# A change to a kernel

A Trainium2 kernel in raw Bass. Each change is traced through the code before it is run; then its result is given, and at the end why.

## The inputs

From the reference program:

~~~python
kernel_name = 'mk_adaln_attn_ffn_d1_seqx_r4_6756a5'
~~~

The reference program's inputs, by name, type and shape:

~~~text
x: float32 [64, 64, 512]
itok_B_0_7: int32 [64]
fside_8xS_0: float32 [8, 64]
itok_B_1_198: int32 [64]
L0_cond_weights: float32 [8, 64, 64]
L0_attn_Wq: float32 [512, 512]
L0_attn_Wk: float32 [512, 512]
L0_attn_Wv: float32 [512, 512]
L0_attn_Wo: float32 [512, 512]
L0_cond2_weights: float32 [200, 64, 64]
L0_ffn_w_up: float32 [1024, 512]
L0_ffn_w_down: float32 [512, 1024]
~~~

## The kernel

This version passes the check below. Parts that the changes do not touch are left out, as marked.

~~~python
from contextlib import ExitStack
import concourse.bass as bass
from concourse import mybir
ALU = mybir.AluOpType
ACT = mybir.ActivationFunctionType
AX = mybir.AxisListType
F32 = mybir.dt.float32
F32R = mybir.dt.float32r
BF16 = mybir.dt.bfloat16
I32 = mybir.dt.int32
RADD = bass.bass_isa.ReduceOp.add
P = 128
B, T, D = 64, 64, 512
H, DH = 16, 32
FF = 1024
NPAIR = B // 2
KC = D // P
FC = FF // P
HC = P // DH
GT = 2 * P
AHEAD = 4
MAGIC = 12582912.0
QB = 127.0
EPS = 1e-5
N_CST = H * T + P + P + HC
HALF = 2048
def adaln_attn_ffn(nc, x, idx1, bias_table, idx2, w1, wqT, wkT, wvT, woT, w2, upT, downT, cst, out):
    ctx = ExitStack()
    with ctx:
        def sb(name, shape, dt=F32):
            return ctx.enter_context(nc.sbuf_tensor(name, shape, dt))
        def sem(name):
            return ctx.enter_context(nc.semaphore(name))
        names = ["wk", "wq", "wv", "wo"]
        w_hi = {n: sb(f"{n}_hi", [P, KC, D], F32R) for n in names}
        w_lo = {n: sb(f"{n}_lo", [P, KC, D], F32R) for n in names}
        up_w = sb("up_w", [P, KC, FF], BF16)
        down_w = sb("down_w", [P, FC, D], BF16)
        cst_sb = sb("cst_sb", [P, N_CST])
# ... lines 40 to 86 left out
        ps01, ps23, ps45, ps67 = [ctx.enter_context(nc.psum_tensor(f"bank{i}{i + 1}", [P, 1024], F32)) for i in (0, 2, 4, 6)]
        bank = [ps[:, n * 512:n * 512 + 512] for ps in (ps01, ps23, ps45, ps67) for n in range(2)]
# ... lines 89 to 127 left out
        s_scale = sem("s_scale")
        s_down = sem("s_down")
        a_hhi = sem("a_hhi")
        a_qk = sem("a_qk")
        a_v = sem("a_v")
        a_exp = sem("a_exp")
        a_pt = sem("a_pt")
# ... lines 135 to 148 left out
        d_olo = sem("d_olo")
        d_x1 = sem("d_x1")
        d_colmax1 = sem("d_colmax1")
        d_max1 = sem("d_max1")
# ... lines 153 to 161 left out
        d_fly = sem("d_fly")
        d_colmax = sem("d_colmax")
        d_max2 = sem("d_max2")
        d_lim2 = sem("d_lim2")
        d_inv2 = sem("d_inv2")
        d_scale2 = sem("d_scale2")
        d_back2 = sem("d_back2")
        d_scaled = sem("d_scaled")
        d_round2 = sem("d_round2")
        d_q2t = sem("d_q2t")
        d_g = sem("d_g")
        d_out = sem("d_out")
        d_hlo1 = sem("d_hlo1")
        p_hlo = sem("p_hlo")
        p_pn = sem("p_pn")
        p_g = sem("p_g")
        p_glo = sem("p_glo")
        DOWN, WO, QK0, QK1, VAL, QK2, QK3 = range(7)
        N_STEP = NPAIR + 3
        N_JOBS = 2 * KC
        LAST_JOB = 4 * (NPAIR - 2)
        def pair(p):
            return 0 <= p < NPAIR
        def jobs_done(c, n):
            return N_JOBS + min(4 * c + n + 1, LAST_JOB)
        def next_group(c):
            return 4 * c < LAST_JOB
        def ring(c, n):
            return bank[2 + (7 * c + n) % 2]
        def cond_out(ps):
            return ps[:, :].rearrange("p (e n) -> p e n", e=2)[:, :, 0:KC * T].rearrange("p e (m t) -> p e m t", m=KC)
        def h_out(c):
            return cond_out((ps67, ps45)[c % 2] if c < AHEAD else ps01)
        pv_out = ps67[:, :].rearrange("p (b n) -> p b n", b=2)[:, :, 0:2 * P].rearrange("p b (a t) -> p b a t", a=KC // 2)
        def by_bank(t):
            return t.rearrange("p (a b) t -> p b a t", b=2)
        def by_batch(t):
            return t.rearrange("p m (e t) -> p e m t", e=2)
        def ffn_stage(n, half):
            return (late[:, :], hid[:].rearrange("p a b c -> p (a b c)"))[half]
        def ffn_half(n, half):
            return (up_w, down_w)[n][:].rearrange("p a b -> p (a b)")[:, half * HALF:(half + 1) * HALF]
        def butterflies(eng, src, dst, st, done):
            w = 1 << st
            sv = src.rearrange("p (a two w) t -> p a two w t", two=2, w=w)
            dv = dst.rearrange("p (a two w) t -> p a two w t", two=2, w=w)
            for n, op in enumerate((ALU.add, ALU.subtract)):
                eng.tensor_tensor(dv[:, :, n], sv[:, :, 0], sv[:, :, 1], op).then_inc(done, 1)
        def flat(t):
            return t[:].rearrange(("p a b -> p (a b)", "p a b c -> p (a b c)", "p a b c d -> p (a b c d)")[len(t.shape) - 3])
        STAGES = {"wk": [(k_bd, 0, KC)], "wq": [(s, 0, KC)], "wv": [(v_kd, 0, KC)], "wo": [(x1, 0, 2), (gT, 2, 3), (gT2, 3, 4)]}
        def part(w, k0, k1):
            return w[:, k0:k1, :].rearrange("p a b -> p (a b)")
        JOBS = [("wk", m) for m in range(KC)] + [("wq", m) for m in range(KC)]
        block = ctx.enter_context(nc.Block())
        def load_x(eng, p, sl):
            eng.dma_start(x_in[:, sl, :], x[bass.ds(p * P, P), :]).then_inc(s_cin1[sl], 16)
        def first_index(eng, p):
            return [eng.value_load(idx_sb[0:1, bass.ds(p * 2 + e, 1)], min_val=0, max_val=w1.shape[0] - 1) for e in range(2)]
# ... lines 221 to 231 left out
        def _(sp):
            sp.dma_start(idx_sb[0:1, 0:B], idx1.rearrange("(a n) -> a n", a=1)).then_inc(s_idx1, 16)
            sp.dma_start(idx_sb[0:1, B:2 * B], idx2.rearrange("(a n) -> a n", a=1)).then_inc(s_idx2, 16)
            def load_cond1(c, free):
                index = first_index(sp, c)
                sp.wait_ge(d_h, free)
                load_x(sp, c, c % 2)
                load_w1_bias(sp, c % 2, index)
            def load_cond2(c):
                sl = c % 2
                sp.dma_start(x_res[:, sl, :], x[bass.ds(c * P, P), :]).then_inc(s_cin2[sl], 16)
                for e in range(2):
                    b = sp.value_load(idx_sb[0:1, bass.ds(c * 2 + (e + B), 1)], min_val=0, max_val=w2.shape[0] - 1)
                    r = slice(e * T, e * T + T)
                    sp.dma_start(w2_in[r, sl, :], w2[bass.ds(b, 1)].rearrange("a c d -> (a c) d")).then_inc(s_cin2[sl], 16)
            load_x(sp, 0, 0)
            load_x(sp, 1, 1)
            sp.wait_ge(s_idx1, 16)
            load_w1_bias(sp, 0, first_index(sp, 0))
            sp.wait_ge(s_cin1[0], 80)
            sp.wait_ge(s_cin1[1], 80)
            sp.dma_start(cst_sb[:, H * T:], cst[:, H * T:]).then_inc(s_cst, 16)
            sp.dma_start(flat(pT), cst[:, 0:H * T]).then_inc(s_alibi, 16)
            for c in range(2, 6):
                load_cond1(c, c - 1)
            sp.wait_ge(s_idx2, 16)
            for c in range(2):
                load_cond2(c)
            for half in range(2):
                sp.wait_ge(s_fclip, half + 1)
                load_ffn_weight(sp, 1, half)
            for c in range(N_STEP):
                if pair(c + 6):
                    load_cond1(c + 6, c + 5)
                if pair(c - 3):
                    sp.wait_ge(d_out, c - 2)
                    sp.dma_start(out[bass.ds((c - 3) * P, P), :], out_sb[:, (c - 3) % 2, :]).then_inc(s_stored[(c - 3) % 2], 16)
                if c >= 1 and pair(c + 1):
                    sp.wait_ge(s_g, c)
                    load_cond2(c + 1)
            sp.wait_ge(s_stored[0], 16 * (NPAIR // 2))
            sp.wait_ge(s_stored[1], 16 * (NPAIR // 2))
        @block.tensor
        def _(pe):
# ... lines 276 to 283 left out
            def cond1(c):
                condition(h_out(c), x_in[:, c % 2, :], w1_in[:, c % 2, :]).then_inc(s_h, 1)
            def split_product(dst, lhs, rhs):
                parts = [(0, 0), (0, 1), (1, 0)]
                for k in range(KC):
                    for n, (a, b) in enumerate(parts):
                        mm = pe.matmul(dst, lhs(a, k), rhs(b, k), start=(k == 0 and n == 0),
                                       stop=(k == KC - 1 and n == 2))
                return mm
            def qk_job(group, job, dst):
                name, m = JOBS[job]
                w, h = (w_hi[name], w_lo[name]), (h_hi, h_lo)
                split_product(dst[:, 0:GT], lambda a, k: w[a][:, k, m * P:(m + 1) * P],
                              lambda b, k: h[b][:, group % 2, k, :]).then_inc(s_qk, 1)
            def keep_clock(n, bf, dst=bank[0]):
                for _ in range(n):
                    pe.matmul(dst, bf[:, 0:P], bf[:, 0:512], start=True, stop=True)
            def scores(c):
                pe.wait_ge(a_qk, N_JOBS + 8 * (c // 2))
                pe.wait_ge(a_kbd, c + 1)
                for m in range(KC):
                    for r in range(2):
                        rows = slice(r * T, r * T + T)
                        for e in range(2):
                            t0 = (c % 2) * P + e * T
                            dst = bank[r][e * T:e * T + T, :].rearrange("q (a h b k) -> q a b h k", a=2, h=2, b=2)
                            mm = pe.matmul(dst[:, m // 2, m % 2], qT[rows, (c // 2) % 2, m, t0:t0 + T],
                                           k_bd[rows, c % 2, m, :, e * T:e * T + T], start=True, stop=True)
                        if m == KC - 1:
                            mm.then_inc(s_s, 1)
            def qk(c, n):
                job = 4 * c + n
                if job % N_JOBS == 0:
                    pe.wait_ge(p_hlo, c + 4)
                if n == 0 and c >= 3:
                    pe.wait_ge(d_out, c - 2)
                elif n == 0 and c >= 1:
                    pe.wait_ge(a_qk, jobs_done(c - 1, 2))
                elif n == 0:
                    pe.wait_ge(a_v, 1)
                if n == 1 and c >= 1:
                    pe.wait_ge(d_x1, c)
                if n == 2:
                    pe.wait_ge(a_qk, jobs_done(c, 1))
                if n == 3:
                    pe.wait_ge(a_qk, jobs_done(c, 0))
                    pe.wait_ge(a_v, c + 1)
                qk_job(1 + job // N_JOBS, job % N_JOBS, ring(c, (QK0, QK1, QK2, QK3)[n]))
            def v_product(c):
                if c == 0:
                    pe.wait_ge(s_wlo, 3)
                elif next_group(c):
                    pe.wait_ge(a_qk, jobs_done(c, 0))
                else:
                    pe.wait_ge(d_out, c - 2)
                w, h = (w_hi["wv"], w_lo["wv"]), (h_hi, h_lo)
                t = slice((c % 2) * P, (c % 2) * P + P)
                split_product(ring(c, VAL), lambda a, k: h[a][:, (c // 2) % 2, k, t],
                              lambda b, k: w[b][:, k, :]).then_inc(s_v, 1)
            def w_total(n):
                pe.wait_ge(s_cst, 16)
                pe.wait_ge(s_fsum, 3 * n + 1)
                pe.matmul(ps_total, wsum[:, n, 5:6].broadcast_to([P, P]), had[:, 0:1], start=True, stop=True).then_inc(s_ftotal, 1)
            def turn_p(c, r):
                if r == 0 and pair(c + AHEAD):
                    pe.wait_ge(d_h, c + AHEAD + 1)
                pe.wait_ge(p_pn, 2 * c + r + 1)
                for m in range(KC):
                    j = 8 * r + 2 * m
                    mm = pe.transpose(bank[r][:, m * P:(m + 1) * P],
                                      s[:, c % 2, j:j + 2, :].rearrange("p h k -> p (h k)"), ident)
                mm.then_inc(s_pt, 1)
            def pv(c):
                if c >= 1:
                    pe.wait_ge(a_y, c)
                pe.wait_ge(a_pt, 2 * c + 2)
                for a in range(KC // 2):
                    for e in range(2):
                        n = a * P + e * T
                        for j in range(HC):
                            d = slice(j * DH, j * DH + DH)
                            for b in range(2):
                                rows = slice(b * T, b * T + T)
                                mm = pe.matmul(bank[6 + b][d, n:n + T], v_kd[rows, c % 4, e, a, d],
                                               pT[rows, j // 2, 2 * a + j % 2, e * T:e * T + T], start=True, stop=True)
                mm.then_inc(s_pv, 1)
            def o_product(c):
                if c == 0:
                    pe.wait_ge(s_wlo, 4)
                pe.wait_ge(d_olo, c + 1)
                if next_group(c):
                    pe.wait_ge(a_qk, jobs_done(c, 3))
                else:
                    pe.wait_ge(a_v, c + 1)
                w, o = (w_hi["wo"], w_lo["wo"]), (oT_hi, oT_lo)
                split_product(ring(c + 1, WO), lambda a, k: o[a][:, k, :],
                              lambda b, k: w[b][:, k, :]).then_inc(s_wo, 1)
            def cond2(c):
                pe.wait_ge(d_x1, c + 1)
                condition(cond_out(ps67), x1[:, c % 2, :], w2_in[:, c % 2, :]).then_inc(s_g, 1)
            def hadamard1(f):
                if f == 0:
                    pe.wait_ge(d_hadr, 1)
                pe.wait_ge(a_ghi, f + 1)
                pe.wait_ge(p_glo, f + 1)
                for part in (g_hi, g_lo):
                    mm = pe.matmul(bank[6], had_r[:, :], part[:].rearrange("p a b -> p (a b)"),
                                   start=part is g_hi, stop=part is g_lo)
                mm.then_inc(s_f1, 1)
            def turn_max1(f):
                pe.wait_ge(d_colmax1, f + 1)
                pe.transpose(ps_max1, y_max[:, :], ident).then_inc(s_maxt1, 1)
            def spread_scale1(f):
                pe.wait_ge(d_scale1, f + 1)
                pe.matmul(ps_scale1, sc1[:, f % 2, 3:4].broadcast_to([P, P]), ident, start=True, stop=True).then_inc(s_scale1, 1)
            def up(f, half):
                if half == 0:
                    pe.wait_ge(d_q1t, f + 1)
                if f == 0:
                    pe.wait_ge(s_fready, 2)
                for m in range(4 * half, 4 * half + 4):
                    for k in range(KC):
                        mm = pe.matmul(ps45[:, m * P:(m + 1) * P], up_w[:, k, m * P:(m + 1) * P], q1T[:, k, :],
                                       start=(k == 0), stop=(k == KC - 1))
                mm.then_inc(s_up, 1)
            def hadamard2(f, half):
                if f == 0:
                    pe.wait_ge(d_hadr, 1)
                pe.wait_ge(d_sqlo, 2 * f + half + 1)
                for part in (sq_hi, sq_lo):
                    mm = pe.matmul(bank[4 + half], had_r[:, :], part[:, 4 * half:4 * half + 4, :].rearrange("p a b -> p (a b)"),
                                   start=part is sq_hi, stop=part is sq_lo)
                mm.then_inc(s_f2, 1)
            def turn_max(f):
                pe.wait_ge(d_colmax, f + 1)
                pe.transpose(ps_max, hid_max[:, :], ident).then_inc(s_maxt, 1)
            def spread_scale(f):
                pe.wait_ge(d_scale2, f + 1)
                pe.matmul(ps_scale, sc2[:, f % 2, 4:5].broadcast_to([P, P]), ident, start=True, stop=True).then_inc(s_scale, 1)
            def down(f):
                if f == 0:
                    pe.wait_ge(s_fready, 4)
                pe.wait_ge(d_q2t, f + 1)
                if next_group(f + 2):
                    pe.wait_ge(a_qk, jobs_done(f + 2, 2))
                elif pair(f + 1):
                    pe.wait_ge(d_x1, f + 2)
                else:
                    pe.wait_ge(d_out, f - 1)
                for k in range(FC):
                    mm = pe.matmul(ring(f + 3, DOWN), q2T[:, k, :], down_w[:, k, :], start=(k == 0), stop=(k == FC - 1))
                mm.then_inc(s_down, 1)
            pe.wait_ge(s_zero, 1)
            keep_clock(27, zeros)
            def first_cond1(c):
                pe.wait_ge(s_cin1[c % 2], 80 * (c // 2 + 1))
                cond1(c)
            def next_cond1(c):
                pe.wait_ge(s_cin1[c % 2], (c // 2 + 3) * 80)
                pe.wait_ge(d_h, c + AHEAD)
                pe.wait_ge(d_alibi, 2 * c + 2)
                cond1(c + AHEAD)
            def first_job():
                for n, (w, h) in enumerate(((w_hi, h_hi), (w_lo, h_hi), (w_hi, h_lo))):
# ... lines 448 to 450 left out
                    for k in range(KC):
                        mm = pe.matmul(bank[2][:, 0:GT], w["wk"][:, k, 0:P], h[:, 0, k, :], start=(n == 0 and k == 0),
                                       stop=(n == 2 and k == KC - 1))
                mm.then_inc(s_qk, 1)
            first_cond1(0)
            first_cond1(1)
            keep_clock(7, zeros, bank[3])
            pe.wait_ge(s_wlo, 1)
            pe.wait_ge(a_hhi, 2)
            first_job()
            for job in range(1, 8):
                if job % KC == 0:
                    pe.wait_ge(s_wlo, job // KC + 1)
                if job >= 2:
                    pe.wait_ge(a_qk, job - 1)
                qk_job(0, job, bank[2 + job % 2])
                if job >= 6:
                    first_cond1(job - 4)
            for c in range(N_STEP):
                if pair(c):
                    scores(c)
                if c == 0:
                    w_total(0)
                    v_product(0)
                if pair(c - 2):
                    up(c - 2, 0)
                    up(c - 2, 1)
                if c == NPAIR + 2:
                    keep_clock(10, up_w[:, 0, :])
                if pair(c - 3):
                    down(c - 3)
                if c == NPAIR + 1:
                    keep_clock(6, up_w[:, 0, :])
                if c == 1:
                    qk(1, 0)
                if pair(c - 1):
                    o_product(c - 1)
                if pair(c - 2):
                    hadamard2(c - 2, 0)
                    hadamard2(c - 2, 1)
                if c == 1:
                    qk(1, 1)
                if pair(c - 1):
                    cond2(c - 1)
                if next_group(c) and c != 1:
                    qk(c, 0)
                    qk(c, 1)
                if pair(c + AHEAD):
                    next_cond1(c)
                if pair(c) and c > 0:
                    v_product(c)
                if c == 1:
                    w_total(1)
                if c == NPAIR:
                    keep_clock(12, up_w[:, 0, :])
                if c == NPAIR + 1:
                    keep_clock(22, up_w[:, 0, :])
                if pair(c - 2):
                    turn_max(c - 2)
                if pair(c - 1):
                    hadamard1(c - 1)
                if next_group(c):
                    qk(c, 2)
                if c == NPAIR:
                    keep_clock(6, up_w[:, 0, :])
                if pair(c - 1):
                    turn_max1(c - 1)
                if pair(c):
                    turn_p(c, 0)
                if c >= NPAIR:
                    keep_clock(5, up_w[:, 0, :])
                if pair(c - 2):
                    spread_scale(c - 2)
                if pair(c):
                    turn_p(c, 1)
                if next_group(c):
                    qk(c, 3)
                if pair(c - 1):
                    spread_scale1(c - 1)
                if pair(c):
                    pv(c)
        @block.scalar
        def _(act):
            def load_w(name, src):
                rows = src.rearrange("(k p) n -> p k n", p=P)
                for t, k0, k1 in STAGES[name]:
                    act.dma_start(flat(t).rearrange("p (k n) -> p k n", k=k1 - k0), rows[:, k0:k1, :]).then_inc(s_wraw[name], 16)
            def split_w(name):
                act.wait_ge(s_wraw[name], 16 * len(STAGES[name]))
                for t, k0, k1 in STAGES[name]:
                    ins = act.activation(part(w_hi[name], k0, k1), flat(t), ACT.Copy)
                ins.then_inc(a_whi, 1)
            def copy_hi(c):
                act.wait_ge(d_h, c + 1)
                act.activation(h_hi[:, (c // 2) % 2, :, (c % 2) * P:(c % 2) * P + P], h_sum[:, c % 2],
                               ACT.Copy).then_inc(a_hhi, 1)
            def copy_qk(count, group, job, src):
                act.wait_ge(s_qk, count)
                name, m = JOBS[job]
                act.activation((kT if name == "wk" else qT)[:, group % 2, m, :], src[:, 0:GT], ACT.Copy).then_inc(a_qk, 1)
            def copy_next_qk(c, n):
                job = 4 * c + n
                copy_qk(N_JOBS + job + 1, 1 + job // N_JOBS, job % N_JOBS, ring(c, (QK0, QK1, QK2, QK3)[n]))
            def copy_v(c):
                act.wait_ge(s_v, c + 1)
                blocks = ring(c, VAL).rearrange("t (a b n) -> t a b n", b=2, n=P)
                for e in range(2):
                    for b in range(2):
                        ins = act.activation(v_kd[b * T:b * T + T, c % 4, e], blocks[e * T:e * T + T, :, b, :], ACT.Copy)
                ins.then_inc(a_v, 1)
            def spread_k(c):
                act.wait_ge(a_qk, N_JOBS * (c // 2) + KC)
                t = slice((c % 2) * P, (c % 2) * P + P)
                for h in range(2):
                    ins = act.activation(k_bd[:, c % 2, :, h, :], kT[:, (c // 2) % 2, :, t], ACT.Copy, scale=slot_mask[:, h:h + 1])
                ins.then_inc(a_kbd, 1)
            def exp(c, half):
                act.wait_ge(d_max, 2 * c + half + 1)
                for j in range(8 * half, 8 * half + 8):
                    ins = act.activation(s[:, c % 2, j, :], s[:, c % 2, j, :], ACT.Exp, bias=srow[:, 0, j:j + 1], scale=-1.0,
                                         accum_out=srow[:, 1, j:j + 1])
                ins.then_inc(a_exp, 1)
            def copy_pt(c, r):
                act.wait_ge(s_pt, 2 * c + r + 1)
                act.activation(pT[:, r].rearrange("p a b -> p (a b)"), bank[r], ACT.Copy).then_inc(a_pt, 1)
# ... lines 576 to 578 left out
            def copy_g(c):
                act.wait_ge(s_g, c + 1)
                if c >= 1:
                    act.wait_ge(d_q1, c)
                act.activation(by_batch(gT[:]), cond_out(ps67), ACT.Copy).then_inc(a_g, 1)
            def split_g(f):
                if f == NPAIR - 1:
                    act.wait_ge(d_g, 4)
                else:
                    act.wait_ge(p_g, 4 * f + 4)
                if f >= 1:
                    act.wait_ge(s_f1, f)
                act.activation(g_hi[:], gT[:], ACT.Copy).then_inc(a_ghi, 1)
            def copy_y(f):
                act.wait_ge(s_f1, f + 1)
                act.activation(gT[:].rearrange("p a b -> p (a b)"), bank[6], ACT.Copy).then_inc(a_y, 1)
# ... lines 595 to 602 left out
            def square_hi(f, half):
                act.wait_ge(a_sq, 2 * f + half + 1)
                act.activation(half_of(sq_hi, half), half_of(sq, half), ACT.Copy).then_inc(a_sqhi, 1)
            def copy_odd(f, half):
                act.wait_ge(s_f2, 2 * f + half + 1)
                odd = ps_f2[:, 4 * half:4 * half + 4].rearrange("p (a two) t -> p a two t", two=2)[:, :, 1]
                act.activation(hid_odd[:, 2 * half:2 * half + 2, :], odd, ACT.Copy).then_inc(a_odd, 1)
            def w_abs_sum(n, half):
                act.wait_ge(s_fraw[half], 16 * (n + 1))
                act.activation(ffn_half(n, half), ffn_stage(n, half), ACT.Abs, accum_out=wsum[:, n, half:half + 1]).then_inc(a_fsum, 1)
            def w_round(n, half):
                act.wait_ge(s_fsum, 3 * n + 3)
                st = ffn_stage(n, half)
                act.activation(st, st, ACT.Copy, bias=MAGIC, scale=wsum[:, n, 4:5]).then_inc(a_fround, 1)
# ... lines 617 to 629 left out
            copy_qk(1, 0, 0, bank[2])
            load_ffn_weight(act, 0, 1)
            load_w("wo", woT)
            split_w("wv")
            for job in range(1, 4):
                copy_qk(job + 1, 0, job, bank[2 + job % 2])
            act.wait_ge(s_mask, 1)
            act.wait_ge(s_wlo, 1)
            spread_k(0)
            for job in range(4, 8):
                copy_qk(job + 1, 0, job, bank[2 + job % 2])
                if job == 6:
                    copy_hi(2)
            copy_hi(3)
            w_round(0, 0)
            w_round(0, 1)
            for c in range(N_STEP):
                if pair(c + 1):
                    spread_k(c + 1)
                if c == 2:
                    act.wait_ge(s_fclip, 3)
                if pair(c - 2):
                    relu(c - 2, 0)
                    square(c - 2, 0)
                    relu(c - 2, 1)
                    square_hi(c - 2, 0)
                    square(c - 2, 1)
                    square_hi(c - 2, 1)
                if c == 1:
                    w_abs_sum(1, 0)
                if pair(c):
                    exp(c, 0)
                if pair(c - 2):
                    copy_odd(c - 2, 0)
                    copy_odd(c - 2, 1)
                if c == 0:
                    act.wait_ge(s_wlo, 3)
                    copy_v(0)
                if c == 1:
                    copy_next_qk(1, 0)
                    copy_next_qk(1, 1)
                if pair(c - 1):
                    copy_g(c - 1)
                if next_group(c) and c != 1:
                    copy_next_qk(c, 0)
                if pair(c):
                    exp(c, 1)
                if c == 1:
                    w_abs_sum(1, 1)
                if next_group(c) and c != 1:
                    copy_next_qk(c, 1)
                if pair(c - 1):
                    split_g(c - 1)
                if pair(c) and c > 0:
                    copy_v(c)
                if c == 1:
                    w_round(1, 0)
                if pair(c - 1):
                    copy_y(c - 1)
                if pair(c + AHEAD):
                    copy_hi(c + AHEAD)
                if pair(c):
                    copy_pt(c, 0)
                    copy_pt(c, 1)
                if next_group(c):
                    copy_next_qk(c, 2)
                    copy_next_qk(c, 3)
                if pair(c):
                    copy_o(c)
                if c == 1:
                    w_round(1, 1)
        @block.vector
        def _(dve):
            dve.memset(zeros[:, 0:4 * P], 0.0).then_inc(s_zero, 1)
            def hi_part(name):
                dve.wait_ge(s_wraw[name], 16 * len(STAGES[name]))
                for t, k0, k1 in STAGES[name]:
                    dve.tensor_copy(part(w_hi[name], k0, k1), flat(t)).then_inc(d_whi, 1)
            def lo_part(name, hi_done, count):
# ... lines 709 to 712 left out
            def w_abs_sum(n, half):
                dve.wait_ge(s_fraw[half], 16 * (n + 1))
                dve.tensor_reduce(wsum[:, n, half:half + 1], ffn_stage(n, half), AX.X, ALU.add,
                                  apply_absolute_value=True).then_inc(d_fsum, 1)
            def add_bias(c):
                dve.wait_ge(s_h, c + 1)
                b = bias_in[:, c % 2, :].rearrange("p (e t) -> p e t", e=2).unsqueeze(2).broadcast_to([P, 2, KC, T])
                dve.tensor_tensor(by_batch(h_sum[:, c % 2]), h_out(c), b, ALU.add).then_inc(d_h, 1)
            def w_total(n):
                dve.wait_ge((d_fsum, a_fsum)[n], 2)
                dve.tensor_tensor(wsum[:, n, 5:6], wsum[:, n, 0:1], wsum[:, n, 1:2], ALU.add).then_inc(s_fsum, 1)
            def w_scale(n):
                dve.wait_ge(s_ftotal, n + 1)
                dve.tensor_scalar(wsum[:, n, 3:4], ps_total, 1.0 / (D * FF), EPS, ALU.mult, ALU.max).then_inc(s_fsum, 1)
                dve.wait_ge(s_fsum, 3 * n + 2)
                dve.reciprocal(wsum[:, n, 4:5], wsum[:, n, 3:4]).then_inc(s_fsum, 1)
            def clip_low(n, half):
                dve.wait_ge(a_fround, 2 * n + half + 1)
                dve.tensor_scalar(ffn_half(n, half), ffn_stage(n, half), MAGIC, -1.0, ALU.subtract, ALU.max).then_inc(s_fclip, 1)
# ... lines 732 to 736 left out
            def add_alibi(c, half):
                hs = slice(8 * half, 8 * half + 8)
                dve.wait_ge(s_s, 2 * c + half + 1)
                dve.scalar_tensor_tensor(s[:, c % 2, hs, :].rearrange("p h k -> p (h k)"), bank[half], -DH ** -0.5,
                                         alibi[:, hs, :].rearrange("p h k -> p (h k)"), ALU.mult, ALU.subtract).then_inc(d_alibi, 1)
            def row_max(c, half):
                hs = slice(8 * half, 8 * half + 8)
                dve.wait_ge(d_alibi, 2 * c + half + 1)
                dve.tensor_reduce(srow[:, 0, hs], s[:, c % 2, hs, :], AX.X, ALU.min).then_inc(d_max, 1)
            def exp_recip(c, half):
                hs = slice(8 * half, 8 * half + 8)
                dve.wait_ge(a_exp, 2 * c + half + 1)
                dve.reciprocal(srow[:, 2, hs], srow[:, 1, hs]).then_inc(d_recip, 1)
# ... lines 750 to 752 left out
            def add_x(c):
                dve.wait_ge(s_wo, c + 1)
                dve.wait_ge(s_cin2[c % 2], (c - c % 2) * 24 + 48)
                if c >= 2:
                    dve.wait_ge(d_out, c - 1)
                dve.tensor_tensor(x1[:, c % 2, :], ring(c + 1, WO), x_res[:, c % 2, :], ALU.add).then_inc(d_x1, 1)
            def col_max1(f):
                dve.wait_ge(a_y, f + 1)
                dve.tensor_reduce(y_max[:, :], gT[:].rearrange("p m t -> p t m"), AX.X, ALU.max,
                                  apply_absolute_value=True).then_inc(d_colmax1, 1)
            def max1(f):
                dve.wait_ge(s_maxt1, f + 1)
                dve.tensor_reduce(sc1[:, f % 2, 0:1], ps_max1, AX.X, ALU.max).then_inc(d_max1, 1)
            def limit1(f):
                dve.wait_ge(d_max1, f + 1)
                dve.tensor_scalar(sc1[:, f % 2, 1:2], sc1[:, f % 2, 0:1], D ** -0.5, EPS, ALU.mult, ALU.max).then_inc(d_lim1, 1)
            def invert1(f):
                dve.wait_ge(d_lim1, f + 1)
                dve.reciprocal(sc1[:, f % 2, 2:3], sc1[:, f % 2, 1:2]).then_inc(d_inv1, 1)
            def scale1(f):
                dve.wait_ge(d_inv1, f + 1)
                dve.tensor_scalar(sc1[:, f % 2, 3:4], sc1[:, f % 2, 2:3], QB, D ** -0.5, ALU.mult, ALU.mult).then_inc(d_scale1, 1)
            def back1(f):
                dve.tensor_scalar(sc1[:, f % 2, 4:5], sc1[:, f % 2, 1:2], wsum[:, 0, 3:4], 1.0 / QB, ALU.mult, ALU.mult).then_inc(d_back1, 1)
            def fold1(f):
                dve.wait_ge(d_back1, f + 1)
                dve.tensor_scalar(sc2[:, f % 2, 1:2], sc1[:, f % 2, 4:5], sc1[:, f % 2, 4:5], FF ** -0.5,
                                  ALU.mult, ALU.mult).then_inc(d_fold1, 1)
            def apply_scale1(f):
                dve.wait_ge(s_scale1, f + 1)
                dve.wait_ge(a_y, f + 1)
                dve.tensor_tensor(gT[:], gT[:], ps_scale1.unsqueeze(1).broadcast_to([P, KC, P]), ALU.mult).then_inc(d_scaled1, 1)
            def round1(f):
                dve.wait_ge(d_scaled1, f + 1)
                dve.tensor_scalar(q1[:], gT[:], MAGIC, MAGIC, ALU.add, ALU.subtract).then_inc(d_q1, 1)
            def clip1(f):
                dve.wait_ge(d_q1, f + 1)
                dve.tensor_scalar(q1T[:], q1[:], QB, -QB, ALU.min, ALU.max).then_inc(d_q1t, 1)
            def square_lo(f, half):
                dve.wait_ge(a_sqhi, 2 * f + half + 1)
                ms = slice(4 * half, 4 * half + 4)
                dve.tensor_tensor(sq_lo[:, ms, :], sq[:, ms, :], sq_hi[:, ms, :].bitcast(F32),
                                  ALU.subtract).then_inc(d_sqlo, 1)
            def fly0(f, half):
                dve.wait_ge(a_odd, 2 * f + half + 1)
                ms = slice(4 * half, 4 * half + 4)
                even = ps_f2[:, ms].rearrange("p (a two) t -> p a two t", two=2)[:, :, 0]
                dst = hid[:, 0, ms].rearrange("p (a two) t -> p a two t", two=2)
                for n, op in enumerate((ALU.add, ALU.subtract)):
                    dve.tensor_tensor(dst[:, :, n], even, hid_odd[:, 2 * half:2 * half + 2, :], op).then_inc(d_fly, 1)
            def fly1(f):
                dve.wait_ge(d_fly, 8 * f + 4)
                butterflies(dve, hid[:, 0], hid[:, 1], 1, d_fly)
            def fly2(f):
                dve.wait_ge(d_fly, 8 * f + 6)
                butterflies(dve, hid[:, 1], hid[:, 0], 2, d_fly)
            def col_max(f):
                dve.wait_ge(d_fly, 8 * f + 8)
                dve.tensor_reduce(hid_max[:, :], hid[:, 0].rearrange("p m t -> p t m"), AX.X, ALU.max,
                                  apply_absolute_value=True).then_inc(d_colmax, 1)
            def max2(f):
                dve.wait_ge(s_maxt, f + 1)
                dve.tensor_reduce(sc2[:, f % 2, 0:1], ps_max, AX.X, ALU.max).then_inc(d_max2, 1)
            def limit2(f):
                dve.wait_ge(d_fold1, f + 1)
                dve.wait_ge(d_max2, f + 1)
                dve.tensor_scalar(sc2[:, f % 2, 2:3], sc2[:, f % 2, 0:1], sc2[:, f % 2, 1:2], EPS, ALU.mult, ALU.max).then_inc(d_lim2, 1)
            def invert2(f):
                dve.wait_ge(d_lim2, f + 1)
                dve.reciprocal(sc2[:, f % 2, 3:4], sc2[:, f % 2, 2:3]).then_inc(d_inv2, 1)
            def scale2(f):
                dve.wait_ge(d_inv2, f + 1)
                dve.tensor_scalar(sc2[:, f % 2, 4:5], sc2[:, f % 2, 3:4], sc2[:, f % 2, 1:2], QB, ALU.mult, ALU.mult).then_inc(d_scale2, 1)
            def back2(f):
                dve.tensor_scalar(sc2[:, f % 2, 5:6], sc2[:, f % 2, 2:3], wsum[:, 1, 3:4], 1.0 / QB, ALU.mult, ALU.mult).then_inc(d_back2, 1)
            def apply_scale2(f):
                dve.wait_ge(s_scale, f + 1)
                dve.tensor_tensor(hid[:, 1], hid[:, 0], ps_scale.unsqueeze(1).broadcast_to([P, FC, P]), ALU.mult).then_inc(d_scaled, 1)
            def round2(f):
                dve.wait_ge(d_scaled, f + 1)
                dve.tensor_scalar(q2, hid[:, 1], MAGIC, MAGIC, ALU.add, ALU.subtract).then_inc(d_round2, 1)
            def clip2(f):
                dve.wait_ge(d_round2, f + 1)
                dve.tensor_scalar(q2T[:], q2, QB, -QB, ALU.min, ALU.max).then_inc(d_q2t, 1)
            def add_out(f):
                sl = f % 2
                dve.wait_ge(s_down, f + 1)
                dve.wait_ge(d_back2, f + 1)
                if f >= 2:
                    dve.wait_ge(s_stored[sl], (f - sl) * 8)
                dve.scalar_tensor_tensor(out_sb[:, sl, :], ring(f + 3, DOWN), sc2[:, sl, 5:6], x1[:, sl, :],
                                         ALU.mult, ALU.add).then_inc(d_out, 1)
            hi_part("wk")
            lo_part("wk", d_whi, 1)
# ... lines 847 to 853 left out
            dve.tensor_copy(had_r[:, :], had).then_inc(d_hadr, 1)
            for c in range(2, 4):
                w_abs_sum(0, c - 2)
                dve.wait_ge(p_hlo, 2)
                if c == 3:
                    dve.wait_ge(d_hlo1, 1)
                add_bias(c)
            w_total(0)
            dve.wait_ge(p_alibi, 4)
            w_scale(0)
            for c in range(N_STEP):
                if pair(c - 1):
                    split_o(c - 1)
                if pair(c):
                    add_alibi(c, 0)
                if pair(c - 3):
                    back2(c - 3)
                if pair(c - 2):
                    fold1(c - 2)
                if pair(c):
                    row_max(c, 0)
                    add_alibi(c, 1)
                if pair(c - 3):
                    add_out(c - 3)
                if pair(c):
                    row_max(c, 1)
                if c == 2:
                    clip_low(1, 1)
                if pair(c - 2):
                    square_lo(c - 2, 0)
                    square_lo(c - 2, 1)
                if pair(c - 1):
                    add_x(c - 1)
                if pair(c - 2):
                    fly0(c - 2, 0)
                    fly0(c - 2, 1)
                if c == NPAIR:
                    dve.wait_ge(a_g, c)
                    butterflies(dve, gT[:], gT2[:], 0, d_g)
                    dve.wait_ge(d_g, 2)
                    butterflies(dve, gT2[:], gT[:], 1, d_g)
                if pair(c - 2):
                    fly1(c - 2)
                    fly2(c - 2)
                if pair(c):
                    exp_recip(c, 0)
                if pair(c - 2):
                    col_max(c - 2)
                if pair(c + AHEAD) and c > 0:
                    dve.wait_ge(p_hlo, c + 3)
                    add_bias(c + AHEAD)
                if pair(c - 2):
                    max2(c - 2)
                if pair(c):
                    exp_recip(c, 1)
                if c == 0:
                    dve.wait_ge(p_hlo, c + 3)
                    add_bias(c + AHEAD)
                if c == 1:
                    w_total(1)
                    w_scale(1)
                if pair(c - 2):
                    limit2(c - 2)
                    invert2(c - 2)
                if pair(c - 1):
                    col_max1(c - 1)
                if pair(c - 2):
                    scale2(c - 2)
                if pair(c - 1):
                    max1(c - 1)
                    limit1(c - 1)
                    invert1(c - 1)
                    scale1(c - 1)
                if pair(c - 2):
                    apply_scale2(c - 2)
                if pair(c - 1):
                    apply_scale1(c - 1)
                    round1(c - 1)
                    clip1(c - 1)
                if pair(c - 2):
                    round2(c - 2)
                if pair(c - 1):
                    back1(c - 1)
                if pair(c - 2):
                    clip2(c - 2)
                if c == 0:
                    clip_low(0, 0)
                    clip_low(0, 1)
                    hi_part("wo")
                    lo_part("wo", d_whi, 4)
                if c == 1:
                    clip_high(0)
                    clip_low(1, 0)
                if c == 2:
                    clip_high(1)
        @block.gpsimd
        def _(pool):
            def split_lo(c, count=1):
                pool.wait_ge(a_hhi, c + 1)
                dst = (slice(None), (c // 2) % 2, slice(None), slice((c % 2) * P, (c % 2) * P + P))
                pool.tensor_tensor(h_lo[dst], h_sum[:, c % 2], h_hi[dst].bitcast(F32), ALU.subtract).then_inc(p_hlo, count)
            def normalize(c, half):
                hs = slice(8 * half, 8 * half + 8)
                pool.wait_ge(d_recip, 2 * c + half + 1)
                pool.tensor_tensor(s[:, c % 2, hs, :], s[:, c % 2, hs, :], srow[:, 2, hs].unsqueeze(2).broadcast_to([P, 8, T]),
                                   ALU.mult).then_inc(p_pn, 1)
            split_lo(0, 2)
            pool.wait_ge(s_cst, 16)
            pool.tensor_tensor(slot_mask[:, :], head_mask[:, 0:2], head_mask[:, 2:4], ALU.add).then_inc(s_mask, 1)
            by_half = flat(pT).rearrange("p (a b r h k) -> p r a h b k", a=2, b=2, r=2, h=2)
            pool.wait_ge(s_alibi, 16)
            for r in range(2):
                for a in range(2):
                    pool.tensor_copy(alibi[:, 8 * r + 4 * a:8 * r + 4 * a + 4, :].rearrange("p (h b) k -> p h b k", b=2),
                                     by_half[:, r, a]).then_inc(p_alibi, 1)
            split_lo(2)
            split_lo(3)
            def turn_g(f):
                pool.wait_ge(a_g, f + 1)
                butterflies(pool, gT[:], gT2[:], 0, p_g)
                pool.wait_ge(p_g, 4 * f + 2)
                butterflies(pool, gT2[:], gT[:], 1, p_g)
            def split_g_lo(f):
                pool.wait_ge(a_ghi, f + 1)
                pool.tensor_tensor(g_lo[:], gT[:], g_hi[:].bitcast(F32), ALU.subtract).then_inc(p_glo, 1)
            for c in range(N_STEP):
                if 0 <= c - 1 < NPAIR - 1:
                    turn_g(c - 1)
                if pair(c - 1):
                    split_g_lo(c - 1)
                if pair(c):
                    normalize(c, 0)
                    normalize(c, 1)
                if pair(c + AHEAD):
                    split_lo(c + AHEAD)
_ORDER = ["x", "itok_B_0_7", "fside_8xS_0", "itok_B_1_198", "L0_cond_weights", "L0_attn_Wq", "L0_attn_Wk",
          "L0_attn_Wv", "L0_attn_Wo", "L0_cond2_weights", "L0_ffn_w_up", "L0_ffn_w_down"]
_TRANSPOSED = {"L0_attn_Wq", "L0_attn_Wk", "L0_attn_Wv", "L0_attn_Wo", "L0_ffn_w_up", "L0_ffn_w_down"}
def _constants():
    import numpy as np
    slopes = 0.5 ** (np.arange(1, H + 1, dtype=np.float32) * np.float32(8.0 / H))
    q, k = np.arange(P)[:, None] % T, np.arange(T)[None, :]
    bias = np.where(k <= q, 1.0, 0.0)[:, None, :] * slopes[None, :, None] * (k - q)[:, None, :]
    bias = np.where((k <= q)[:, None, :], bias, -1e30).reshape(P, H * T)
    had = np.ones((1, 1))
    while had.shape[0] < P:
        had = np.block([[had, had], [had, -had]])
    mask = (np.arange(P)[:, None] // DH == np.arange(HC)[None, :])
    return np.concatenate([bias, had, np.eye(P), mask], axis=1).astype(np.float32)
def kernel(**inputs):
# ... lines 1004 to 1009 left out
    def give(name, a):
        arrays[name] = a
        args.append(nc.dram_tensor(name, a.shape, _mybir.dt.from_np(a.dtype), kind="ExternalInput").ap())
# ... lines 1013 to 1020 left out
    o = nc.dram_tensor("out_0_dram", (B * T, D), F32, kind="ExternalOutput").ap()
# ... lines 1022 to 1025 left out
~~~

## The check

Each version is built for the chip and then run in the instruction-level simulator with its race detector on. The run must end, and the outputs must be finite and agree with the reference within bounds. A version can fail by a data race, a semaphore race, a deadlock, NaN or inf, wrong values, a read of memory that it has not written, or a refusal by the build. The simulator fills memory that was never written with NaN and refuses most reads of bytes that still belong to an earlier tile. The race detector takes semaphore waits and drains, with what follows from them, as order. Queue order serves between TensorE's matmuls and transposes, except in the row-tile case below; on another engine it does not order a compute instruction's write after an earlier compute instruction's read, whatever the distance. It also counts as data races, when nothing orders them, two engines on one PSUM bank and 32-partition quadrant, reads included; two matmuls from different row tiles of one tiling mode into one bank and quadrant; and two Pool instructions in which different Q7 cores both read or both write the same 16 partitions, the cores being counted from each operand's start partition. A wait on an engine's compute instruction covers its earlier compute instructions. Most reads of SBUF or PSUM bytes last written under another tensor's name are refused, padding included.

## Change 1, to the kernel above

~~~diff
--- before.py
+++ after.py
@@ -176,7 +176,7 @@
         p_pn = sem("p_pn")
         p_g = sem("p_g")
         p_glo = sem("p_glo")
-        DOWN, WO, QK0, QK1, VAL, QK2, QK3 = range(7)
+        DOWN, WO, QK0, VAL, QK1, QK2, QK3 = range(7)
         N_STEP = NPAIR + 3
         N_JOBS = 2 * KC
         LAST_JOB = 4 * (NPAIR - 2)
@@ -319,23 +319,18 @@
                     pe.wait_ge(d_out, c - 2)
                 elif n == 0 and c >= 1:
                     pe.wait_ge(a_qk, jobs_done(c - 1, 2))
-                elif n == 0:
-                    pe.wait_ge(a_v, 1)
-                if n == 1 and c >= 1:
-                    pe.wait_ge(d_x1, c)
+                if n == 1:
+                    pe.wait_ge(a_qk, jobs_done(c, 0))
                 if n == 2:
+                    pe.wait_ge(a_v, c + 1)
+                if n == 3:
                     pe.wait_ge(a_qk, jobs_done(c, 1))
-                if n == 3:
-                    pe.wait_ge(a_qk, jobs_done(c, 0))
-                    pe.wait_ge(a_v, c + 1)
                 qk_job(1 + job // N_JOBS, job % N_JOBS, ring(c, (QK0, QK1, QK2, QK3)[n]))
             def v_product(c):
                 if c == 0:
                     pe.wait_ge(s_wlo, 3)
-                elif next_group(c):
-                    pe.wait_ge(a_qk, jobs_done(c, 0))
                 else:
-                    pe.wait_ge(d_out, c - 2)
+                    pe.wait_ge(d_x1, c)
                 w, h = (w_hi["wv"], w_lo["wv"]), (h_hi, h_lo)
                 t = slice((c % 2) * P, (c % 2) * P + P)
                 split_product(ring(c, VAL), lambda a, k: h[a][:, (c // 2) % 2, k, t],
@@ -374,7 +369,7 @@
                 if next_group(c):
                     pe.wait_ge(a_qk, jobs_done(c, 3))
                 else:
-                    pe.wait_ge(a_v, c + 1)
+                    pe.wait_ge(d_out, c - 2)
                 w, o = (w_hi["wo"], w_lo["wo"]), (oT_hi, oT_lo)
                 split_product(ring(c + 1, WO), lambda a, k: o[a][:, k, :],
                               lambda b, k: w[b][:, k, :]).then_inc(s_wo, 1)
@@ -399,6 +394,8 @@
             def up(f, half):
                 if half == 0:
                     pe.wait_ge(d_q1t, f + 1)
+                elif f >= 1:
+                    pe.wait_ge(d_scaled, f)
                 if f == 0:
                     pe.wait_ge(s_fready, 2)
                 for m in range(4 * half, 4 * half + 4):
@@ -426,6 +423,8 @@
                 pe.wait_ge(d_q2t, f + 1)
                 if next_group(f + 2):
                     pe.wait_ge(a_qk, jobs_done(f + 2, 2))
+                elif pair(f + 2):
+                    pe.wait_ge(a_v, f + 3)
                 elif pair(f + 1):
                     pe.wait_ge(d_x1, f + 2)
                 else:
@@ -489,46 +488,48 @@
                     hadamard2(c - 2, 0)
                     hadamard2(c - 2, 1)
                 if c == 1:
-                    qk(1, 1)
+                    next_cond1(1)
+                    v_product(1)
                 if pair(c - 1):
                     cond2(c - 1)
                 if next_group(c) and c != 1:
                     qk(c, 0)
+                if pair(c + AHEAD) and c != 1:
+                    next_cond1(c)
+                if pair(c) and c > 1:
+                    v_product(c)
+                if next_group(c):
                     qk(c, 1)
-                if pair(c + AHEAD):
-                    next_cond1(c)
-                if pair(c) and c > 0:
-                    v_product(c)
                 if c == 1:
                     w_total(1)
                 if c == NPAIR:
                     keep_clock(12, up_w[:, 0, :])
-                if c == NPAIR + 1:
-                    keep_clock(22, up_w[:, 0, :])
-                if pair(c - 2):
-                    turn_max(c - 2)
+                if pair(c):
+                    turn_p(c, 0)
                 if pair(c - 1):
                     hadamard1(c - 1)
                 if next_group(c):
                     qk(c, 2)
+                if c == NPAIR + 1:
+                    keep_clock(22, up_w[:, 0, :])
+                if pair(c):
+                    turn_p(c, 1)
+                if pair(c - 2):
+                    turn_max(c - 2)
                 if c == NPAIR:
                     keep_clock(6, up_w[:, 0, :])
                 if pair(c - 1):
                     turn_max1(c - 1)
-                if pair(c):
-                    turn_p(c, 0)
+                if next_group(c):
+                    qk(c, 3)
                 if c >= NPAIR:
                     keep_clock(5, up_w[:, 0, :])
+                if pair(c - 1):
+                    spread_scale1(c - 1)
+                if pair(c):
+                    pv(c)
                 if pair(c - 2):
                     spread_scale(c - 2)
-                if pair(c):
-                    turn_p(c, 1)
-                if next_group(c):
-                    qk(c, 3)
-                if pair(c - 1):
-                    spread_scale1(c - 1)
-                if pair(c):
-                    pv(c)
         @block.scalar
         def _(act):
             def load_w(name, src):
@@ -644,8 +645,6 @@
             w_round(0, 0)
             w_round(0, 1)
             for c in range(N_STEP):
-                if pair(c + 1):
-                    spread_k(c + 1)
                 if c == 2:
                     act.wait_ge(s_fclip, 3)
                 if pair(c - 2):
@@ -661,33 +660,35 @@
                     exp(c, 0)
                 if pair(c - 2):
                     copy_odd(c - 2, 0)
-                    copy_odd(c - 2, 1)
                 if c == 0:
                     act.wait_ge(s_wlo, 3)
                     copy_v(0)
                 if c == 1:
                     copy_next_qk(1, 0)
-                    copy_next_qk(1, 1)
                 if pair(c - 1):
                     copy_g(c - 1)
+                if pair(c - 2):
+                    copy_odd(c - 2, 1)
                 if next_group(c) and c != 1:
                     copy_next_qk(c, 0)
                 if pair(c):
                     exp(c, 1)
                 if c == 1:
                     w_abs_sum(1, 1)
-                if next_group(c) and c != 1:
-                    copy_next_qk(c, 1)
                 if pair(c - 1):
                     split_g(c - 1)
                 if pair(c) and c > 0:
                     copy_v(c)
+                if pair(c - 1):
+                    copy_y(c - 1)
+                if next_group(c):
+                    copy_next_qk(c, 1)
                 if c == 1:
                     w_round(1, 0)
-                if pair(c - 1):
-                    copy_y(c - 1)
                 if pair(c + AHEAD):
                     copy_hi(c + AHEAD)
+                if pair(c + 1):
+                    spread_k(c + 1)
                 if pair(c):
                     copy_pt(c, 0)
                     copy_pt(c, 1)
@@ -868,22 +869,26 @@
                     add_alibi(c, 0)
                 if pair(c - 3):
                     back2(c - 3)
-                if pair(c - 2):
-                    fold1(c - 2)
                 if pair(c):
                     row_max(c, 0)
                     add_alibi(c, 1)
+                    if c < 3:
+                        row_max(c, 1)
+                if c == 2:
+                    clip_low(1, 1)
+                if pair(c - 2):
+                    square_lo(c - 2, 0)
+                    square_lo(c - 2, 1)
                 if pair(c - 3):
                     add_out(c - 3)
-                if pair(c):
+                if pair(c - 2):
+                    back1(c - 2)
+                if pair(c - 1):
+                    add_x(c - 1)
+                if pair(c):
+                    exp_recip(c, 0)
+                if pair(c) and c >= 3:
                     row_max(c, 1)
-                if c == 2:
-                    clip_low(1, 1)
-                if pair(c - 2):
-                    square_lo(c - 2, 0)
-                    square_lo(c - 2, 1)
-                if pair(c - 1):
-                    add_x(c - 1)
                 if pair(c - 2):
                     fly0(c - 2, 0)
                     fly0(c - 2, 1)
@@ -892,49 +897,48 @@
                     butterflies(dve, gT[:], gT2[:], 0, d_g)
                     dve.wait_ge(d_g, 2)
                     butterflies(dve, gT2[:], gT[:], 1, d_g)
-                if pair(c - 2):
-                    fly1(c - 2)
-                    fly2(c - 2)
-                if pair(c):
-                    exp_recip(c, 0)
-                if pair(c - 2):
-                    col_max(c - 2)
                 if pair(c + AHEAD) and c > 0:
                     dve.wait_ge(p_hlo, c + 3)
                     add_bias(c + AHEAD)
                 if pair(c - 2):
-                    max2(c - 2)
+                    fly1(c - 2)
+                    fold1(c - 2)
+                    fly2(c - 2)
                 if pair(c):
                     exp_recip(c, 1)
+                if pair(c - 2):
+                    col_max(c - 2)
                 if c == 0:
                     dve.wait_ge(p_hlo, c + 3)
                     add_bias(c + AHEAD)
                 if c == 1:
                     w_total(1)
                     w_scale(1)
+                if pair(c - 1):
+                    col_max1(c - 1)
+                if pair(c - 2):
+                    max2(c - 2)
+                if pair(c - 1):
+                    max1(c - 1)
                 if pair(c - 2):
                     limit2(c - 2)
-                    invert2(c - 2)
-                if pair(c - 1):
-                    col_max1(c - 1)
-                if pair(c - 2):
-                    scale2(c - 2)
-                if pair(c - 1):
-                    max1(c - 1)
+                if pair(c - 1):
                     limit1(c - 1)
                     invert1(c - 1)
+                if pair(c - 2):
+                    invert2(c - 2)
+                if pair(c - 1):
                     scale1(c - 1)
                 if pair(c - 2):
-                    apply_scale2(c - 2)
+                    scale2(c - 2)
                 if pair(c - 1):
                     apply_scale1(c - 1)
                     round1(c - 1)
                     clip1(c - 1)
                 if pair(c - 2):
+                    apply_scale2(c - 2)
+                if pair(c - 2):
                     round2(c - 2)
-                if pair(c - 1):
-                    back1(c - 1)
-                if pair(c - 2):
                     clip2(c - 2)
                 if c == 0:
                     clip_low(0, 0)
@@ -977,12 +981,13 @@
                 pool.wait_ge(a_ghi, f + 1)
                 pool.tensor_tensor(g_lo[:], gT[:], g_hi[:].bitcast(F32), ALU.subtract).then_inc(p_glo, 1)
             for c in range(N_STEP):
+                if pair(c):
+                    normalize(c, 0)
                 if 0 <= c - 1 < NPAIR - 1:
                     turn_g(c - 1)
                 if pair(c - 1):
                     split_g_lo(c - 1)
                 if pair(c):
-                    normalize(c, 0)
                     normalize(c, 1)
                 if pair(c + AHEAD):
                     split_lo(c + AHEAD)
~~~

### Trace

1. The hunks, in order.
- Ring names: VAL goes from 4 to 3 and QK1 from 3 to 4. `ring` places them in banks 2 and 3.
- `qk`, `v_product`, `o_product`, `down`: the waits that free ring banks.
- `up`: half 1 gains a wait on `d_scaled`.
- PE loop: `next_cond1(1)`, `v_product`, `qk(c, 1)`, `turn_p`, `turn_max`, `spread_scale` and `pv` change places.
- ACT loop: `spread_k`, `copy_odd(.,1)`, `copy_next_qk(c,1)` and `copy_y` move.
- DVE loop: `fold1`, `back1`, `add_out`, `row_max(.,1)`, `exp_recip(.,0)`, `add_bias`, `max2`, `col_max1` and the scale chains move.
- Pool: `normalize(c, 0)` goes before `turn_g`.

2. Does each ring use wait for the reader two positions back? Positions are 7c+n; equal parity means equal bank.
- QK0 (7c+2) follows DOWN (7c): `pe.wait_ge(d_out, c - 2)`. For c=1,2 no DOWN exists, and `jobs_done(c - 1, 2)` covers QK2 of c-1.
- VAL (7c+3) follows WO (7c+1): `pe.wait_ge(d_x1, c)`.
- QK1 waits for QK0's copy, QK2 for `a_v` c+1, and QK3 for QK1's copy.
- The next WO (7c+8) waits for QK3 (7c+6), and DOWN of c+1 (7c+7) waits for QK2 (7c+5).

All seven are covered in a middle trip.

3. First trips, where waits were removed. `qk(0,0)` lost `a_v` 1. It writes bank 2, while `v_product(0)` is in bank 3. Bank 2 last held job 6, whose copy makes `a_qk` 7; `scores(0)` already waited for 8. `qk(0,1)` uses bank 2 after `a_qk` 9, `qk(0,2)` bank 3 after `a_v` 1, and `qk(0,3)` bank 2 after `a_qk` 10. At c=1, `qk(1,0)` is in bank 3 after `a_qk` 11, `o_product(0)` in bank 2 after 12, and `v_product(1)` in bank 2 after `d_x1` 1. All closed.

4. Tail. `next_group` is true to c=29.
- c=30: `down(27)` bank 2 after `a_qk` 127; `o_product(29)` bank 3 after 128; VAL 213 bank 3 after `d_x1` 30.
- c=31: `down(28)` bank 3 waits `a_v` 31; `o_product(30)` bank 2 waits `d_out` 28, which is `add_out(27)`; VAL 220 bank 2 waits `d_x1` 31.
- c=32: `down(29)` bank 2 waits `a_v` 32; `o_product(31)` bank 3 waits `d_out` 29.
- c=33: `down(30)` bank 3 waits `d_x1` 32. c=34: `down(31)` bank 2 waits `d_out` 30.

Each names the previous reader of its bank.

5. Can `spread_k` at the end of ACT's trip starve `scores`? `spread_k(c+1)` needs `N_JOBS*((c+1)//2)+KC`. At c=1 that is 12, with 14 already done; at c=3 it is 20, with 22 done. `scores(c+1)` is issued after `pv(c)`, so no cycle arises. kT slot reuse comes two trips later, behind `s_qk` of a matmul issued after `scores` waited on `a_kbd`. The k_bd slot was read by `scores(c-1)`, complete before `exp(c-1)`.

6. Is there a cycle in a middle trip?
- DVE `exp_recip(c,0)` needs `exp(c,0)`, which needs only `row_max(c,0)` and earlier ACT work fed by `up(c-2)`.
- `row_max(c,1)` follows it, and `exp(c,1)` follows that.
- `fly0(c-2,1)` needs `copy_odd(.,1)`, behind `copy_g(c-1)`, behind `cond2(c-1)`, which needs `add_x(c-1)`, earlier on DVE.
- `add_bias(c+4)` needs `next_cond1(c)`, which sits before `turn_p`.
- Pool's `normalize(c,0)` needs `d_recip` 2c+1, and `turn_g(c-1)` needs `copy_g`.
- `turn_p(c,1)` needs `normalize(c,1)`, fed by `split_g` and `exp_recip(c,1)`; neither needs a later PE instruction.
- `qk(c,3)` needs `copy_next_qk(c,1)`, behind `copy_y(c-1)`, behind `hadamard1`, already issued.
- At c=1, `next_cond1(1)` needs `d_h` 5 from trip 0 and `d_alibi` 4. `w_total(1)` needs `w_abs_sum(1,1)`, which follows `exp(1,1)` and no later PE work.

No cycle is found.

7. Are banks 0 and 1 still safe? `next_cond1(c)` waits `d_alibi` 2c+2. `turn_p(c,0)` waits `d_h` c+5, and `turn_p(c,1)` follows it on PE. `scores(c+1)` comes after `pv(c)` and its `a_pt` 2c+2. Yes.

8. h buffers: `copy_hi(c+4)` remains behind `copy_v(c)`, which waited for `v_product(c)`. `split_lo(c+4)` waits `a_hhi` c+5, and `add_bias(c+4)` waits `p_hlo` c+3 for the old h_sum reader. Closed.

9. DVE scalars. `back1(c-2)` now reads sc1 column 1 a trip later; that slot is rewritten only by `limit1(c)` in the next trip, after `fold1` waited `d_back1`. `fold1(c-2)` waits `d_back1` c-1, set earlier in the same trip. `limit2` waits `d_fold1`. `add_out(c-3)` still precedes `add_x(c-1)`, which waits `d_out` c-2 for x1. `round1` may overwrite q1 because `square_lo(c-2)` follows `up(c-2)`, which waited for `clip1(c-2)`. The srow reciprocals are reused after `pv(c-1)`, whose result reaches PE's `o_product` through the omitted `split_o`.

10. Small PSUM results: the views ps_max, ps_max1, ps_scale, ps_scale1 and ps_total are in omitted lines. The passing order had apply_scale2 unordered with `spread_scale1`, with `pv` in banks 6 and 7, and with the next `scores`. So ps_scale and ps_scale1 must lie in different banks, neither in those; the ring occupies 2 and 3, leaving 4 and 5. Now `spread_scale` may overlap `apply_scale1`, and the different banks permit it. `up(f,0)` writes bank 4 after `clip1(f)`, which no longer covers `apply_scale2(f-1)`; `elif f >= 1: pe.wait_ge(d_scaled, f)` guards bank 5. This fits ps_scale in bank 5 and ps_scale1 in bank 4, though no printed line shows it.

11. `col_max1(c-1)` now precedes `max2(c-2)`, so `turn_max1` may write ps_max1 while `max2` reads ps_max. The Trainium skill's PSUM page makes a same-bank, same-quadrant overlap of two engines a collision. In the old order `spread_scale` was unordered with `max1`, so ps_max1 is not in ps_scale's bank. If ps_max is with ps_scale, the pair is safe; its placement is not printed, and nothing printed shows a collision.

12. ps_total: `scores(0)` fills banks 0 and 1 just before `w_total(0)`, so it cannot be there. `turn_p(1,0)` coming earlier therefore does not touch it, and `col_max1(0)` still follows `w_scale(1)`. `relu`, `square`, `split_o`, `copy_o`, `clip_high`, the tensor `late` and the view `q2` are not visible and carry no verdict.

13. Weighing: ring, tail and cross-engine orders all close on printed waits, with no certain fault. The riskiest new access is `up` writing banks 4 and 5 while `apply_scale2` may still read ps_scale, closed by `pe.wait_ge(d_scaled, f)` on the inferred placement. The `max2` and `turn_max1` overlap is the remaining possibility of a bank race. The forecast is that the version should pass.

Verdict before the run: it passes the check (chance of passing: 82 in 100).

### Result

The version passed the check. It also gave the right result on a Trainium2 chip.

## Why change 1 passed

A near version failed with a data race:

~~~text
PsumBankConflict: PSUM bank conflict (core 0): PE WRITE(bank45) and the earlier DVE READ(bank45) both use PSUM bank 5, partitions 0-31, and nothing orders them: the earlier instruction is DVE instruction #90 and engine PE is only synchronized with DVE instructions through #89.
Prior Instruction I-12467 : DVE TensorTensor wait:S[s_scale]>=1 out=[dt.float32@hid_set+1024:[[2048, 128], [1, 1024]]] in=[dt.float32@hid_set:[[2048, 128], [1, 1024]], dt.float32@bank45_set+640:[[1024, 128], [0, 8], [1, 128]]] op=AluOpType.mult  update:S[d_scaled]++1
[cut]
~~~

From that version to this one:

~~~diff
--- before.py
+++ after.py
@@ -395,4 +395,6 @@
                 if half == 0:
                     pe.wait_ge(d_q1t, f + 1)
+                elif f >= 1:
+                    pe.wait_ge(d_scaled, f)
                 if f == 0:
                     pe.wait_ge(s_fready, 2)
~~~

The place most easily broken is `up`'s half 1, where `ps45[:, m * P:(m + 1) * P]` with m from 4 to 7 fills bank 5.

The near version's message shows a DVE TensorTensor mult with `wait:S[s_scale]>=1` and update `d_scaled`. That is `apply_scale2(0)`. It reads `bank45_set+640`, column 128 of bank 5, so `ps_scale` lies there. The PE instruction is cut off; it is likely `up(1, 1)`, issued in trip 3.

Before the change, DVE ran `apply_scale2(c - 2)` ahead of `clip1(c - 1)` in one trip. `up`'s `pe.wait_ge(d_q1t, f + 1)` therefore covered the bank 5 read as well.

The change places `apply_scale2(c - 2)` after `clip1(c - 1)`. This fits the message: PE is synchronized through #89, likely `clip1(1)`, and the reader is #90. The two added lines, `elif f >= 1:` and `pe.wait_ge(d_scaled, f)`, make half 1 wait for `apply_scale2(f - 1)`, and the data race is gone.

The deciding rule is that two engines on one PSUM bank and quadrant need an order. The message, the stated check and the Trainium skill's PSUM page agree on it. On the chip such an overlap is a PSUM_COLLISION with wrong data possible; the near version on a chip is not run.

The trace in hindsight. The forecast was right. Step 10 decided it: `clip1(f)` no longer covers `apply_scale2(f-1)`, and the added wait guards bank 5. Its placement of `ps_scale` in bank 5 was inferred, since the view is in omitted lines; the near version's `bank45_set+640` confirms it. Bank 4 for `ps_scale1` remains an inference. Step 11 left open whether `turn_max1` and `max2` could meet in one bank; the passing run reports no such conflict, though the placement of `ps_max` is still not printed. Steps 9 and 12 leaned on or set aside omitted helpers such as `split_o` and `relu`. The recounted ring positions, tail banks and `a_qk` values 12, 14, 20, 22, 127 and 128 all agree with the code.

To carry over. When a reader of a PSUM bank is moved behind the instruction whose semaphore the bank's next writer waits on, check that this writer gains a wait on the moved reader, counting by bank and quadrant rather than by column.
